# Attention pipeline for few keys: query-row copies and the output take moved within the shared schedule, the take split by PSUM bank

A Trainium2 kernel in raw Bass, reviewed for correctness before it was run.

## The reference

~~~python
import numpy as np
import jax
import jax.numpy as jnp
def _softmax(x, axis=-1):
    return jax.nn.softmax(x, axis=axis)
def _gelu(x):
    return jax.nn.gelu(x, approximate=True)
def _silu(x):
    return jax.nn.silu(x)
def _sigmoid(x):
    return jax.nn.sigmoid(x)
def _layernorm(x, axis=-1, eps=1e-05):
    m = jnp.mean(x, axis=axis, keepdims=True)
    v = jnp.var(x, axis=axis, keepdims=True)
    return (x - m) / jnp.sqrt(v + eps)
def _scatter_add(tgt, idx, src, axis=0):
    return tgt.at[idx].add(src)
def _segment_sum(src, seg, n):
    return jax.ops.segment_sum(src, seg, n)
kernel_name = 'mk_adaln_ffn_d2_seqx_r4_2459a0'
def setup_inputs(seed: int=0):
    np.random.seed(seed)
    _w = jnp.asarray
    def _rec_inputs():
        import jax
        import jax.numpy as jnp
        _rk = jax.random.key(seed)
        x = -0.0002928 + 1 * jax.random.normal(jax.random.fold_in(_rk, 1), (2, 1024, 256), jnp.float32)
        _lenS = 1024 - jax.random.randint(jax.random.fold_in(_rk, 7), (2,), 0, max(1, 1024 // 4) + 1, jnp.int32)
        _lenS2 = 1024 - jax.random.randint(jax.random.fold_in(_rk, 8), (2,), 0, max(1, 1024 // 4) + 1, jnp.int32)
        itok_Sx32_0_1023 = jax.random.randint(jax.random.fold_in(_rk, 12), (1024, 32), 0, 256, jnp.int32)
        condB_uprev = -0.456674 + 0.753242 * jax.random.normal(jax.random.fold_in(_rk, 14), (2,), jnp.float32)
        itok_B_0_15 = jax.random.randint(jax.random.fold_in(_rk, 15), (2,), 0, 16, jnp.int32)
        _validS = jnp.arange(1024)[None, :] < _lenS[:, None]
        _validS2 = jnp.arange(1024)[None, :] < _lenS2[:, None]
        _causal = jnp.tril(jnp.ones((1024, 1024), dtype=bool))
        mask_SxS_bk0 = jnp.logical_not(jnp.broadcast_to(_validS[0:1, :], (1024, 1024)))
        mask_Sx32_bk1 = jnp.ones((1024, 32), dtype=bool)
        return (x, itok_Sx32_0_1023, condB_uprev, itok_B_0_15, mask_SxS_bk0, mask_Sx32_bk1)
    x, itok_Sx32_0_1023, condB_uprev, itok_B_0_15, mask_SxS_bk0, mask_Sx32_bk1 = _rec_inputs()
    def _L0_cond_setup():
        import jax, jax.numpy as jnp
        import numpy as np
        B, S, D, H = (4, 256, 256, 16)
        DH = D // H
        K_SPARSE = 32
        LAMBDA_MAX, ALPHA = (10.0, 5.0)
        SPARSE_THRESHOLD = 1.0
        key = jax.random.key(seed)
        ks = jax.random.split(key, 12)
        x = jax.random.normal(ks[0], (B, S, D), dtype=jnp.float32)
        prior_mask = jax.random.bernoulli(ks[1], 0.1, (S, S))
        prior_indices = jax.random.randint(ks[2], (S, K_SPARSE), 0, S)
        prior_index_mask = jax.random.bernoulli(ks[3], 0.9, (S, K_SPARSE))
        prior_index_mask = prior_index_mask.at[:, 0].set(True)
        u_prev = jax.random.normal(ks[4], (B, 1), dtype=jnp.float32)
        sc = 1.0 / np.sqrt(D)
        Wq = jax.random.normal(ks[5], (D, D), dtype=jnp.float32) * sc
        Wk = jax.random.normal(ks[6], (D, D), dtype=jnp.float32) * sc
        Wv = jax.random.normal(ks[7], (D, D), dtype=jnp.float32) * sc
        Wo = jax.random.normal(ks[8], (D, D), dtype=jnp.float32) * sc
        bq = jnp.zeros((D,), jnp.float32)
        bk = jnp.zeros((D,), jnp.float32)
        bv = jnp.zeros((D,), jnp.float32)
        bo = jnp.zeros((D,), jnp.float32)
        return {'x': x, 'prior_mask': prior_mask, 'prior_indices': prior_indices, 'prior_index_mask': prior_index_mask, 'u_prev': u_prev, 'Wq': Wq, 'bq': bq, 'Wk': Wk, 'bk': bk, 'Wv': Wv, 'bv': bv, 'Wo': Wo, 'bo': bo}
    _L0_cond_all = _L0_cond_setup()
    _L0_cond_in = {k: v for k, v in _L0_cond_all.items() if k in ('Wq', 'bq', 'Wk', 'bk', 'Wv', 'bv', 'Wo', 'bo')}
    del _L0_cond_all
    def _L0_ffn_setup():
        import jax, jax.numpy as jnp
        import numpy as np
        B, S, D = (4, 512, 256)
        N_EXPERTS, EXPERT_SIZE = (16, 64)
        WIDTH = N_EXPERTS * EXPERT_SIZE
        key = jax.random.key(seed)
        k_x, k_w1, k_w2, k_g = jax.random.split(key, 4)
        x = jax.random.normal(k_x, (B, S, D), dtype=jnp.float32)
        w1 = jax.random.normal(k_w1, (D, WIDTH), dtype=jnp.float32) / np.sqrt(D).astype(np.float32)
        b1 = jnp.zeros((WIDTH,), dtype=jnp.float32)
        w2 = jax.random.normal(k_w2, (WIDTH, D), dtype=jnp.float32) / np.sqrt(WIDTH).astype(np.float32)
        b2 = jnp.zeros((D,), dtype=jnp.float32)
        return {'x': x, 'w1': w1, 'b1': b1, 'w2': w2, 'b2': b2}
    _L0_ffn_all = _L0_ffn_setup()
    _L0_ffn_in = {k: v for k, v in _L0_ffn_all.items() if k in ('w1', 'b1', 'w2', 'b2')}
    del _L0_ffn_all
    def _L1_cond_setup():
        import jax, jax.numpy as jnp
        import numpy as np
        B, N, DIM = (32, 256, 256)
        HID = 1024
        PART = 64
        OUT = 256
        SHARED = OUT - PART
        E = 16
        key = jax.random.key(seed)
        ks = jax.random.split(key, 8)
        s = 0.02
        return {'x': jax.random.normal(ks[0], (B, N, DIM), dtype=jnp.float32), 'indices': jax.random.randint(ks[1], (B,), 0, E, dtype=jnp.int64), 'fc1_w': jax.random.normal(ks[2], (HID, DIM), dtype=jnp.float32) * s, 'fc1_b': jnp.zeros((HID,), dtype=jnp.float32), 'fc2_w': jax.random.normal(ks[3], (SHARED, HID), dtype=jnp.float32) * s, 'fc2_b': jnp.zeros((SHARED,), dtype=jnp.float32), 'experts_w': jax.random.normal(ks[4], (E, PART, HID), dtype=jnp.float32) * s, 'experts_b': jnp.zeros((E, PART), dtype=jnp.float32)}
    _L1_cond_all = _L1_cond_setup()
    _L1_cond_in = {k: v for k, v in _L1_cond_all.items() if k in ('fc1_w', 'fc1_b', 'fc2_w', 'fc2_b', 'experts_w', 'experts_b')}
    del _L1_cond_all
    def _L1_ffn_setup():
        import jax, jax.numpy as jnp
        import numpy as np
        K_TOP = 2
        key = jax.random.key(seed)
        k1, k2, k3 = jax.random.split(key, 3)
        B, S, H, E = (4, 512, 256, 8)
        hidden_states = jax.random.normal(k1, (B, S, H), dtype=jnp.float32)
        router_w = jax.random.normal(k2, (E, H), dtype=jnp.float32) * 0.02
        expert_weights = jax.random.normal(k3, (E, H, H), dtype=jnp.float32) * 0.02
        return {'hidden_states': hidden_states, 'router_w': router_w, 'expert_weights': expert_weights}
    _L1_ffn_all = _L1_ffn_setup()
    _L1_ffn_in = {k: v for k, v in _L1_ffn_all.items() if k in ('router_w', 'expert_weights')}
    del _L1_ffn_all
    return {'x': x, 'itok_Sx32_0_1023': itok_Sx32_0_1023, 'condB_uprev': condB_uprev, 'itok_B_0_15': itok_B_0_15, 'mask_SxS_bk0': mask_SxS_bk0, 'mask_Sx32_bk1': mask_Sx32_bk1, 'L0_cond_Wq': _L0_cond_in['Wq'], 'L0_cond_bq': _L0_cond_in['bq'], 'L0_cond_Wk': _L0_cond_in['Wk'], 'L0_cond_bk': _L0_cond_in['bk'], 'L0_cond_Wv': _L0_cond_in['Wv'], 'L0_cond_bv': _L0_cond_in['bv'], 'L0_cond_Wo': _L0_cond_in['Wo'], 'L0_cond_bo': _L0_cond_in['bo'], 'L0_ffn_w1': _L0_ffn_in['w1'], 'L0_ffn_b1': _L0_ffn_in['b1'], 'L0_ffn_w2': _L0_ffn_in['w2'], 'L0_ffn_b2': _L0_ffn_in['b2'], 'L1_cond_fc1_w': _L1_cond_in['fc1_w'], 'L1_cond_fc1_b': _L1_cond_in['fc1_b'], 'L1_cond_fc2_w': _L1_cond_in['fc2_w'], 'L1_cond_fc2_b': _L1_cond_in['fc2_b'], 'L1_cond_experts_w': _L1_cond_in['experts_w'], 'L1_cond_experts_b': _L1_cond_in['experts_b'], 'L1_ffn_router_w': _L1_ffn_in['router_w'], 'L1_ffn_expert_weights': _L1_ffn_in['expert_weights']}
def reference(x, itok_Sx32_0_1023, condB_uprev, itok_B_0_15, mask_SxS_bk0, mask_Sx32_bk1, L0_cond_Wq, L0_cond_bq, L0_cond_Wk, L0_cond_bk, L0_cond_Wv, L0_cond_bv, L0_cond_Wo, L0_cond_bo, L0_ffn_w1, L0_ffn_b1, L0_ffn_w2, L0_ffn_b2, L1_cond_fc1_w, L1_cond_fc1_b, L1_cond_fc2_w, L1_cond_fc2_b, L1_cond_experts_w, L1_cond_experts_b, L1_ffn_router_w, L1_ffn_expert_weights):
    import jax
    import jax.numpy as jnp
    def _L0_cond_ref(x, prior_mask, prior_indices, prior_index_mask, u_prev, Wq, bq, Wk, bk, Wv, bv, Wo, bo):
        import jax, jax.numpy as jnp
        import numpy as np
        B, S, D, H = (4, 256, 256, 16)
        DH = D // H
        K_SPARSE = 32
        LAMBDA_MAX, ALPHA = (10.0, 5.0)
        SPARSE_THRESHOLD = 1.0
        Bb, Ss, Dd = x.shape
        scale = 1.0 / jnp.sqrt(jnp.asarray(DH, x.dtype))
        def proj(W, b):
            return (x @ W.T + b).reshape(Bb, Ss, H, DH).transpose(0, 2, 1, 3)
        Q, K, V = (proj(Wq, bq), proj(Wk, bk), proj(Wv, bv))
        lam = LAMBDA_MAX * jnp.exp(-ALPHA * u_prev.reshape(Bb))
        use_sparse = lam >= SPARSE_THRESHOLD
        scores = jnp.einsum('bhqd,bhkd->bhqk', Q, K) * scale
        prior_bias = jnp.where(prior_mask[:Ss, :Ss], 0.0, -1.0).astype(x.dtype)
        bias = lam[:, None, None, None] * prior_bias[None, None]
        dense_out = jnp.einsum('bhqk,bhkd->bhqd', jax.nn.softmax(scores + bias, axis=-1), V)
        idx = prior_indices[:Ss]
        Kg = K[:, :, idx]
        Vg = V[:, :, idx]
        s_scores = jnp.einsum('bhsd,bhskd->bhsk', Q, Kg) * scale
        s_scores = jnp.where(prior_index_mask[:Ss][None, None], s_scores, jnp.asarray(-jnp.inf, x.dtype))
        sparse_out = jnp.einsum('bhsk,bhskd->bhsd', jax.nn.softmax(s_scores, axis=-1), Vg)
        out = jnp.where(use_sparse[:, None, None, None], sparse_out, dense_out)
        out = out.transpose(0, 2, 1, 3).reshape(Bb, Ss, Dd)
        return out @ Wo.T + bo
    def _L0_ffn_ref(x, w1, b1, w2, b2):
        import jax, jax.numpy as jnp
        import numpy as np
        B, S, D = (4, 512, 256)
        N_EXPERTS, EXPERT_SIZE = (16, 64)
        WIDTH = N_EXPERTS * EXPERT_SIZE
        h = jax.nn.relu(jnp.einsum('bsd,dw->bsw', x, w1) + b1)
        return jnp.einsum('bsw,wd->bsd', h, w2) + b2
    def _L1_cond_ref(x, indices, fc1_w, fc1_b, fc2_w, fc2_b, experts_w, experts_b):
        import jax, jax.numpy as jnp
        import numpy as np
        B, N, DIM = (32, 256, 256)
        HID = 1024
        PART = 64
        OUT = 256
        SHARED = OUT - PART
        E = 16
        h = jax.nn.gelu(jnp.einsum('bnd,hd->bnh', x, fc1_w) + fc1_b, approximate=False)
        shared = jnp.einsum('bnh,sh->bns', h, fc2_w) + fc2_b
        We = experts_w[indices]
        be = experts_b[indices]
        expert_x = jnp.einsum('bnh,bph->bnp', h, We) + be[:, None, :]
        return jnp.concatenate([shared, expert_x], axis=-1)
    def _L1_ffn_ref(hidden_states, router_w, expert_weights):
        import jax, jax.numpy as jnp
        import numpy as np
        K_TOP = 2
        B, S, H = hidden_states.shape
        x = hidden_states.reshape(-1, H)
        logits = x @ router_w.T
        probs = jax.nn.softmax(logits, axis=-1)
        topk_vals, topk_idx = jax.lax.top_k(probs, K_TOP)
        topk_w = topk_vals / (topk_vals.sum(-1, keepdims=True) + 1e-06)
        expert_out = jnp.einsum('nh,eho->eno', x, expert_weights)
        combined = jnp.take_along_axis(expert_out.transpose(1, 0, 2), topk_idx[:, :, None], axis=1)
        combined = combined.transpose(1, 0, 2)
        remap_bias = jnp.take_along_axis(probs, topk_idx, axis=1).T[:, :, None]
        weights = topk_w.T[:, :, None]
        out = ((combined + remap_bias) * weights).sum(axis=0)
        return out.reshape(B, S, H)
    x = x + _L0_ffn_ref(_L0_cond_ref(x, mask_SxS_bk0, itok_Sx32_0_1023, mask_Sx32_bk1, condB_uprev[:, None], L0_cond_Wq, L0_cond_bq, L0_cond_Wk, L0_cond_bk, L0_cond_Wv, L0_cond_bv, L0_cond_Wo, L0_cond_bo), L0_ffn_w1, L0_ffn_b1, L0_ffn_w2, L0_ffn_b2)
    x = x + _L1_ffn_ref(_L1_cond_ref(x, itok_B_0_15, L1_cond_fc1_w, L1_cond_fc1_b, L1_cond_fc2_w, L1_cond_fc2_b, L1_cond_experts_w, L1_cond_experts_b), L1_ffn_router_w, L1_ffn_expert_weights)
    return x
_drawn_inputs = setup_inputs
def setup_inputs(seed=0):
    import zlib
    import numpy as np
    out = dict(_drawn_inputs(seed))
    spreads = {'L0_cond_bq': (0.0, 0.504),
     'L0_cond_bk': (0.0, 0.8),
     'L0_cond_bv': (0.0, 0.1),
     'L0_cond_bo': (0.0, 0.1),
     'L0_ffn_b1': (0.0, 0.1),
     'L0_ffn_b2': (0.0, 0.1),
     'L1_cond_fc1_b': (0.0, 0.417),
     'L1_cond_fc2_b': (0.0, 0.1),
     'L1_cond_experts_b': (0.0, 0.374)}
    factors = {'L1_cond_experts_w': 2.67}
    for name, (base, spread) in spreads.items():
        noise = np.random.default_rng([zlib.crc32(name.encode()), seed]).standard_normal(out[name].shape)
        drawn = base * np.exp(spread * noise) if base else spread * noise
        out[name] = jnp.asarray(drawn.astype(out[name].dtype))
    for name, factor in factors.items():
        out[name] = (out[name] * factor).astype(out[name].dtype)
    return out
~~~

## The kernel before

This version passed the check below.

Parts that the change does not touch are left out, as marked.

~~~python
import concourse.bass as bass
from concourse import mybir
from contextlib import ExitStack
import numpy as np
F32 = mybir.dt.float32
F32R = mybir.dt.float32r
F16 = mybir.dt.float16
BF16 = mybir.dt.bfloat16
I32 = mybir.dt.int32
U8 = mybir.dt.uint8
U32 = mybir.dt.uint32
ALU = mybir.AluOpType
ACT = mybir.ActivationFunctionType
AX = mybir.AxisListType
P = 128
B, S, D, H = 2, 1024, 256, 16
DH = D // H
K_SPARSE = 32
N = B * S
KD = D // P
WIDTH = 1024
KW = WIDTH // P
SHARED = 192
PART = D - SHARED
NE = 8
HG = 4
GROUPS = H // HG
AUG = 64
QB = 4
VW = 32
VC = DH + 1
FEW_KEYS = 256
LAMBDA_MAX, ALPHA = 10.0, 5.0
SCALE = 1.0 / 4.0
BIG = 1.0e30
FMAX = 3.0e38
QC = 512
CHUNKS = N // QC
UNITS = B * GROUPS
JOBS = 8
OF_POOL = (3, 8, 13, 18, 23, 28)
OF_ACT = (4, 10, 16, 22, 27)
NUMBER = {"_pool": len(OF_POOL), "_act": len(OF_ACT), "_dve": K_SPARSE - len(OF_POOL) - len(OF_ACT)}
AHEAD_AT = (1, 1, 4, 6)
LAG = 12
C_ID, C_HM, C_E8, C_KEY, C_SUM, C_END = 0, 128, 136, 144, 152, 184
NT, NQ = FEW_KEYS // P, S // P
STEPS = 8
KEY_SETS = FEW_KEYS // 32
EQ_RING = 8
HALF = NQ // 2
FILLS = 2 * UNITS
SLOTS = 3
LEAD, SPLIT = 4, 6
PROJ_FROM = 3
ADD_AFTER = (1, 2, 4, 5, 7)
LOGGED = (3, 7)
# ... lines 58 to 74 left out
def bass_adaln_ffn(nc, io, out):
    ctx = ExitStack()
    with ctx:
        def sb(name, shape, dt, at=ctx):
            return at.enter_context(nc.sbuf_tensor(name, shape, dt))
        def sem(name):
            return ctx.enter_context(nc.semaphore(name))
# ... lines 82 to 90 left out
        psG = ctx.enter_context(nc.psum_tensor("psG", [P, 2, 512], F32))
        psS = ctx.enter_context(nc.psum_tensor("psS", [P, 2, 512], F32))
        psO = ctx.enter_context(nc.psum_tensor("psO", [P, 2, 512], F32))
        psM = ctx.enter_context(nc.psum_tensor("psM", [P, 2, 512], F32))
        RING = [psG[:, 0, :], psG[:, 1, :], psS[:, 0, :], psS[:, 1, :]]
# ... lines 96 to 98 left out
        QG = sb("QG", [P, 2, S], F32R, actx)
# ... lines 100 to 108 left out
        L = {k: sem("ld_" + k) for k in ("cst", "ramp", "x0", "x1", "wqkv", "bqkv", "idx", "entries", "u", "small", "cols", "mask")}
        s = {k: sem(k) for k in ("consts_ready", "idx_ready", "lam_exp", "self_setup", "greatest", "greatest_full",
                                 "flag_ready", "attention_done")}
        ATTENTION_SEMS = (
# ... lines 113 to 117 left out
            "s_prob", "qa_copied",
            "pv_done", "ot_out", "on_full", "on_out", "recip", "at_full",
            "at_out", "shift_hi", "shift_ready", "eq_ready_dve", "eq_used_dve", "eq_ready_pool", "eq_used_pool",
            "eq_ready_act", "eq_used_act")
        FEW_SEMS = (
# ... lines 123 to 125 left out
            "q_hi", "q_lo", "g_scores", "g_max", "qa_full", "qat_out", "s_scores", "s_exp", "s_prob",
            "pv_done", "ot_out", "on_full", "recip", "on_out", "at_full", "at_out")
        def setup_dve(dve):
            dve.wait_ge(L["idx"], 32)
# ... lines 130 to 165 left out
        class Few:
            dense = False
            def __init__(self, at):
# ... lines 169 to 179 left out
                self.Qa = sb("few_Qa", [P, SLOTS, HALF, HG, AUG], F32R, at)
                self.OTs = sb("few_OTs", [P, S], F32, at)
                self.An = sb("few_An", [P, NQ, P], F32, at)
                self.rden = sb("few_rden", [P, NQ, HG], F32, at)
# ... lines 184 to 201 left out
                    for j in (2 * k + 2, 2 * k + 3):
                        if j < STEPS:
                            yield "spread", j
                    if PROJ_FROM <= k < STEPS - 1:
                        for j in range(len(ADD_AFTER)):
                            yield "project", (k - PROJ_FROM) * len(ADD_AFTER) + j
                    if k == STEPS - 1:
                        yield "guard_keys", 0
                        yield "fill", 0
                    yield "count", k
                yield "counted", 0
                yield "turn_counts", 0
                yield "turn_counts", 1
                yield "logs", 0
            def due(self):
                n_jobs = UNITS * JOBS
                for t in range(-LEAD, n_jobs + LAG + 20):
                    n = t - LAG
                    if t > -LEAD and (t + LEAD) % JOBS == 0 and (t + LEAD) // JOBS < UNITS:
                        yield "guard_keys", (t + LEAD) // JOBS
                    if (t + 3) % HALF == 0 and 1 <= (t + 3) // HALF < FILLS:
                        yield "fill", (t + 3) // HALF
                    if (n + SPLIT) % JOBS == 0 and 0 <= (n + SPLIT) // JOBS < UNITS:
                        yield "split_keys", (n + SPLIT) // JOBS
                    for tt in range(NT):
                        ahead = n + LEAD - tt
                        if ahead % JOBS == 0 and 0 <= ahead // JOBS < UNITS:
                            yield "score_keys", ahead // JOBS * NT + tt
                    if 0 <= n < n_jobs:
                        yield "score", n
                    if 0 <= t < n_jobs:
                        yield "guard", t
                    if 1 <= n <= n_jobs and (n - 1) % JOBS not in LOGGED:
                        yield "weigh", n - 1
                    if t >= 4 and t % 2 == 0 and (t - 4) // 2 < n_jobs // 2:
                        yield "query_rows", (t - 4) // 2
                    for half in range(2):
                        after = n - 6 - half
                        if after >= 0 and after % HG == 0 and after // HG < 2 * UNITS:
                            yield f"values{half}", after // HG
                    if n >= 11 and (n - 11) % JOBS == 0 and (n - 11) // JOBS < UNITS:
                        yield "take", (n - 11) // JOBS
                    if n >= 13 and (n - 13) % JOBS == 0 and (n - 13) // JOBS < UNITS:
                        yield "norm", (n - 13) // JOBS
                    if n >= 23 and (n - 23) % (2 * JOBS) == 0 and (n - 23) // (2 * JOBS) < UNITS // 2:
                        yield "turn", (n - 23) // (2 * JOBS)
                    if t == n_jobs - 4:
                        yield "first_input", 0
                    for j, after in enumerate(AHEAD_AT):
                        if n - n_jobs == after:
                            yield "ahead", j
            def guard_bank(self, i):
                if i > LAG:
                    return psG, i - 1
                return (psS if i % 2 else psG), i - 2
            def spread_bank(self, k):
                return psM if k % 2 else psO
            def queries(self, b, pair):
                return Qn[:, b, pair * S:(pair + 1) * S].rearrange("p (t e) -> p t e", e=P)
            def query_halves(self, f):
                u, half = divmod(f, 2)
                b, g = divmod(u, GROUPS)
                q = self.queries(b, g // 2)[:, half * HALF:(half + 1) * HALF, (g % 2) * HG * DH:(g % 2 + 1) * HG * DH]
                return q.rearrange("p t (h d) -> p t h d", d=DH), self.Qa[:, f % SLOTS, :, :, :]
            def misc_order(self):
                order = []
                for what, i in [*self.opening(), *self.due()]:
                    if what == "guard_keys" and i % 2 == 0:
                        order += [("qg_out", i), ("qg_out", i + 1), ("kt_out", i // 2)]
                    if what == "score_keys":
                        order.append(("kp_out", i))
                    if what == "query_rows":
                        order.append(("qat_out", i))
                    if what == "norm":
                        order += [("on_out", 2 * i), ("on_out", 2 * i + 1)]
                    if what == "turn":
                        order += [("at_out", 2 * i), ("at_out", 2 * i + 1)]
                return order
# ... lines 280 to 328 left out
            def tensor(self, pe):
# ... lines 330 to 337 left out
                PROJ = [psO[:, 0, :], psO[:, 1, :], psM[:, 0, :], psM[:, 1, :]]
# ... lines 339 to 341 left out
                for what, i in self.opening():
# ... lines 343 to 384 left out
                    if what == "turn_counts":
                        pe.wait_ge(self.s["w_out"], NT)
                        if i:
                            pe.wait_ge(self.s["neg_out"], i)
                        flat = psO[:, :, :].rearrange("p a b -> p (a b)")
                        for m in range(HALF):
                            for tt in range(NT):
# ... lines 392 to 396 left out
                for what, i in self.due():
# ... lines 398 to 405 left out
                    if what == "score_keys":
# ... lines 407 to 411 left out
                        mm.then_inc(self.s["ka_full"], 1)
                    if what == "query_rows":
                        pe.wait_ge(self.s["q_lo"], i // 2 + 1)
                        pe.wait_ge(self.s["g_max"], 4 * (i + 1))
# ... lines 416 to 435 left out
                            mm = nc.tensor.matmul(o, self.identb[:, :],
                                                  Mneg[:, None, st * FEW_KEYS:(st + 1) * FEW_KEYS].to_broadcast([P, 2, FEW_KEYS]),
                                                  start=False, stop=True)
                            mm.then_inc(self.s["g_scores"], 1)
                    if what == "score":
                        r, j = divmod(i % JOBS, HG)
                        logged = i % JOBS in LOGGED
                        pe.wait_ge(self.s["kp_out"], (u + 1) * NT)
                        pe.wait_ge(self.s["qat_out"], (u + 1) * NQ // 2)
                        if logged:
                            pe.wait_ge(self.s["log_lo"], 1)
                        for f in range(2):
                            if i == 0:
                                pe.wait_ge(self.s["g_max"], 2 * LAG)
                            else:
                                pe.wait_ge(self.s["s_exp"], 2 * (i - 1) + f + 1)
                            q = slice(512 * f, 512 * f + 512)
                            mm = nc.tensor.matmul(psS[:, f, :], self.KP[:, u % 2, j, r * P:r * P + P],
                                                  self.QAT[:, u % 2, j // 2, q], start=True, stop=not logged)
                            if logged:
                                nc.tensor.matmul(psS[:, f, :], self.ident32[:, :], self.LL[:, r, q], start=False, stop=False)
                                mm = nc.tensor.matmul(psS[:, f, :], self.ident32[:, :], self.LH[:, r, q], start=False, stop=True)
                            mm.then_inc(self.s["s_scores"], 1)
                    if what in ("values0", "values1"):
                        part = int(what[-1])
                        u, r = divmod(i, 2)
                        b, g = divmod(u, GROUPS)
                        pe.wait_ge(self.s["s_exp"], 2 * HG * (i + 1))
                        pe.wait_ge(self.s["s_prob"], weighed_before(HG * (i + 1)))
                        if r == 0 and u:
                            pe.wait_ge(self.s["ot_out"], u)
                        for j in range(HG):
                            h = g * HG + j
                            mm = nc.tensor.matmul(
                                psO[VW * j:VW * j + VC, part, :],
                                self.VA[:, b, r, h * VC:h * VC + VC], Pr[:, HG * r + j, 512 * part:512 * part + 512],
                                start=(r == 0), stop=(r == NT - 1), tile_position=(0, VW * j))
                        if part:
                            mm.then_inc(self.s["pv_done"], 1)
                    if what == "norm":
                        pe.wait_ge(self.s["ot_out"], i + 1)
                        for k in range(2):
                            ps = misc("on_out", 2 * i + k)
                            for j in range(HALF):
                                mm = nc.tensor.transpose(ps[:, j * P:j * P + P],
                                                         self.OTs[:, (k * HALF + j) * P:(k * HALF + j + 1) * P], ident)
                            mm.then_inc(self.s["on_full"], 1)
                    if what == "turn":
                        pe.wait_ge(self.s["on_out"], (2 * i + 2) * 2)
                        for k in range(2):
                            ps = misc("at_out", 2 * i + k)
                            for j in range(HALF):
                                mm = nc.tensor.transpose(ps[:, j * P:j * P + P], self.An[:, k * HALF + j, :], ident)
                            mm.then_inc(self.s["at_full"], 1)
            def turn_keys(self, pe, misc, i):
                if i % 2:
                    return
                b, g = divmod(i, GROUPS)
                for k in range(2):
                    ps = misc("qg_out", i + k)
                    for j in range(HALF):
                        mm = nc.tensor.transpose(ps[:, j * P:j * P + P], self.queries(b, g // 2)[:, k * HALF + j, :], ident)
                    mm.then_inc(self.s["qg_full"], 1)
                ps = misc("kt_out", i // 2)
                for j in range(NT):
                    mm = nc.tensor.transpose(ps[:, j * P:j * P + P], self.Kn[:, b, j, (g // 2) * P:(g // 2) * P + P], ident)
                mm.then_inc(self.s["kt_full"], 1)
            def act(self, act):
                act.wait_ge(L["cst"], 16)
                nc.scalar.copy(self.identb[:, :], ident).then_inc(self.s["consts"], 1)
                nc.scalar.copy(self.ident32[:, :], ident).then_inc(self.s["consts"], 1)
                nc.scalar.copy(self.sum16[:, :], sum32).then_inc(self.s["consts"], 1)
                for what, i in [*self.opening(), *self.due()]:
                    u = i // JOBS
                    if what == "spread":
                        act.wait_ge(self.s["bc_full"], i + 1)
                        nc.scalar.copy(self.idxb[:, i, :],
                                       self.spread_bank(i)[:, :, :].rearrange("p a b -> p (a b)")).then_inc(self.s["bc_out"], 1)
                    if what == "counted":
                        for tt in range(NT):
                            act.wait_ge(self.s["eq_used"], STEPS * NT - NT + 1 + tt)
                            bank = psS if tt else psG
                            nc.scalar.copy(self.W[:, tt, :], bank[:, :, :].rearrange("p a b -> p (a b)")).then_inc(self.s["w_out"], 1)
                    if what == "logs":
                        act.wait_ge(self.s["atleast1"], 1)
                        nc.scalar.activation(self.logs, self.marks, ACT.Ln).then_inc(self.s["ln_out"], 1)
                        act.wait_ge(self.s["log_ready"], 1)
                        nc.scalar.copy(self.LH[:, :, :], self.logs).then_inc(self.s["log_hi"], 1)
                    if what == "fill":
                        if i == 0:
# ... lines 526 to 529 left out
                        q, qa = self.query_halves(i)
                        nc.scalar.copy(qa[:, :, :, 0:16], q)
                        nc.scalar.copy(qa[:, :, :, 16:32], q).then_inc(self.s["q_hi"], 1)
                    if what == "guard" and i % JOBS == 4 and i // JOBS < len(EARLY):
                        split_hi(act, EARLY[i // JOBS:i // JOBS + 1])
                    if what == "first_input":
                        act.wait_ge(self.s["at_out"], 2 * 2)
                        act.wait_ge(self.s["q_lo"], FILLS)
                        attention_hi(act, 0)
                    if what == "ahead":
                        if i == 0:
                            act.wait_ge(self.s["g_scores"], 2 * JOBS * UNITS)
                            act.wait_ge(L["cols"], 16)
                        dense_act(act, jobs[i:i + 1])
                    if what == "guard_keys" and i % 2 == 0:
                        if i >= 4:
                            act.wait_ge(self.s["g_scores"], 2 * JOBS * (i - 2))
                        for k in range(2):
                            act.wait_ge(self.s["qg_full"], i + k + 1)
                            nc.scalar.copy(QG[:, (i // 2) % 2, k * 512:k * 512 + 512],
                                           self.misc_bank("qg_out", i + k)).then_inc(self.s["qg_out"], 1)
                        if i:
                            act.wait_ge(self.s["kg_ready"], i)
                        act.wait_ge(self.s["kt_full"], i // 2 + 1)
                        nc.scalar.copy(self.KT[:, :], self.misc_bank("kt_out", i // 2)[:, 0:FEW_KEYS]).then_inc(self.s["kt_out"], 1)
                    if what == "score_keys":
                        u, tt = divmod(i, NT)
                        if u == 0:
                            act.wait_ge(self.s["cleared"], 4)
                        if u >= 2:
                            act.wait_ge(self.s["s_scores"], 2 * JOBS * (u - 1))
                        act.wait_ge(self.s["ka_full"], i + 1)
                        ps = self.misc_bank("kp_out", i)[:, 0:2 * P].rearrange("p (a t) -> p a t", t=P)
                        kp = self.KP[:, u % 2, :, tt * P:tt * P + P]
                        nc.scalar.copy(kp[0:AUG, 0::2, :], ps[0:AUG, :, :])
                        nc.scalar.copy(kp[AUG:P, 1::2, :], ps[AUG:P, :, :]).then_inc(self.s["kp_out"], 1)
                    if what == "query_rows":
                        u, st = divmod(2 * i, NQ)
                        act.wait_ge(self.s["qa_full"], i + 1)
                        if u >= 2 and st == 0:
                            act.wait_ge(self.s["s_scores"], 2 * JOBS * (u - 1))
                        ps = self.misc_bank("qat_out", i).rearrange("p (a t) -> p a t", t=2 * P)
                        nc.scalar.copy(self.QAT[:, u % 2, :, st * P:st * P + 2 * P], ps).then_inc(self.s["qat_out"], 1)
                    if what == "score":
                        if i == 0:
                            act.wait_ge(self.s["log_lo"], 1)
                        if i >= JOBS:
                            act.wait_ge(self.s["pv_done"], (i - JOBS) // HG + 1)
                        for f in range(2):
                            act.wait_ge(self.s["s_scores"], 2 * i + f + 1)
                            nc.scalar.activation(Pr[:, i % JOBS, 512 * f:512 * f + 512], psS[:, f, :],
                                                 ACT.Exp, scale=SCALE).then_inc(self.s["s_exp"], 1)
                    if what == "take":
                        act.wait_ge(self.s["pv_done"], 2 * (i + 1))
                        if i:
                            act.wait_ge(self.s["on_full"], i * 2)
                        nc.scalar.copy(self.OTs[:, :], psO[:, :, :].rearrange("p a b -> p (a b)")).then_inc(self.s["ot_out"], 1)
                    if what == "turn":
                        b, half = divmod(i, GROUPS // 2)
                        for k in range(2):
                            n = 2 * i + k
                            act.wait_ge(self.s["at_full"], n + 1)
                            t0 = b * S + k * 512
                            last = n == UNITS - 1
                            nc.scalar.copy(attT[:, half, t0:t0 + 512], self.misc_bank("at_out", n)).then_inc(
                                *((s["attention_done"], 1) if last else (self.s["at_out"], 1)))
            def vector(self, dve):
                tiles = list(self.projected_tiles())
                va = self.VA[:, :, :, :].rearrange("p b t (h w) -> p (b t) h w", w=VC)
                PROJ = [psO[:, 0, :], psO[:, 1, :], psM[:, 0, :], psM[:, 1, :]]
                nc.vector.memset(va[:, :, :, DH:VC], 1.0).then_inc(self.s["ones"], 1)
                def projected(n):
                    dve.wait_ge(self.s["proj_full"], n + 1)
                    if n == 0:
                        dve.wait_ge(L["bqkv"], 16)
                    ps = PROJ[n % 4]
                    is_q, b, tt = tiles[n]
                    if is_q:
                        q = Qn[:, b, :].rearrange("p (g t e) -> p g t e", g=GROUPS // 2, t=NQ)[:, :, tt, :]
                        nc.vector.tensor_tensor(q, ps[:, 0:D].rearrange("p (g e) -> p g e", e=P),
                                                bqkv[:, 0:D].rearrange("p (g e) -> p g e", e=P),
                                                ALU.add).then_inc(self.s["proj_out"], 1)
                    else:
                        nc.vector.tensor_tensor(self.Kn[:, b, tt, :], ps[:, 0:D], bqkv[:, D:2 * D],
                                                ALU.add).then_inc(self.s["kv_out"], 1)
                        nc.vector.tensor_tensor(va[:, b * NT + tt, :, 0:DH], ps[:, D:2 * D].rearrange("p (h d) -> p h d", d=DH),
                                                bqkv[:, 2 * D:3 * D].rearrange("p (h d) -> p h d", d=DH),
                                                ALU.add).then_inc(self.s["proj_out"], 1)
                for what, i in self.opening():
# ... lines 619 to 629 left out
                    if what == "turn_counts":
                        dve.wait_ge(self.s["turned_full"], i + 1)
                        nc.vector.tensor_scalar(Mneg[:, i * S:(i + 1) * S], psO[:, :, :].rearrange("p a b -> p (a b)"),
                                                0.0, -BIG, ALU.is_equal, ALU.mult).then_inc(self.s["neg_out"], 1)
                        if i == 0:
# ... lines 635 to 642 left out
                for what, i in self.due():
# ... lines 644 to 658 left out
                    if what == "weigh":
# ... lines 660 to 662 left out
                        nc.vector.scalar_tensor_tensor(pr, pr, FMAX, self.W[:, r, :], ALU.min,
                                                       ALU.mult).then_inc(self.s["s_prob"], 1)
                    if what == "norm":
                        if i >= 2 and i % 2 == 0:
                            dve.wait_ge(self.s["at_full"], i // 2 * 2)
                        for k in range(2):
                            n = 2 * i + k
                            dve.wait_ge(self.s["on_full"], n + 1)
                            ps = self.misc_bank("on_out", n).rearrange("p (q h w) -> p q h w", h=HG, w=VW)
                            rd = self.rden[:, k * HALF:(k + 1) * HALF, :]
# ... lines 673 to 678 left out
        class Attention:
            def __init__(self, sh, tag, at):
# ... lines 681 to 690 left out
                self.QAT = sb("QAT" + tag, [P, 2, 2, sh.SQ], F32R, at)
                self.OTs = sb("OTs" + tag, [P, sh.SQ], F32, at)
                self.An = sb("An" + tag, [P, sh.NQ, P], F32, at)
                self.rden = sb("rden" + tag, [P, sh.NQ, HG], F32, at)
# ... lines 695 to 716 left out
            def bank_of_counts(self, m):
                return psO[:, :, :].rearrange("p a b -> p (a b)")
            def compare(self, eng, who, m, k, op):
                mine = [j for j in range(K_SPARSE) if self.lister(j) == who]
# ... lines 721 to 748 left out
            def due(self, c):
                sh = self.sh
                n_jobs = UNITS * JOBS
                for t in range(n_jobs + LAG + 20):
                    n = t - LAG
                    if t % JOBS == 0 and t // JOBS < UNITS:
                        yield "guard_keys", t // JOBS
                    if n % JOBS == 0 and 0 <= n // JOBS < UNITS:
                        yield "split_keys", n // JOBS
                        for tt in range(sh.NT):
                            yield "score_keys", n // JOBS * sh.NT + tt
                    if 0 <= n < n_jobs:
                        yield "score", n
                    if 0 <= t < n_jobs:
                        yield "guard", t
                    if 1 <= n <= n_jobs:
                        yield "weigh", n - 1
                    if t >= 3 and (t - 2) % sh.NBK == 0 and (t - 2) // sh.NBK - 1 < n_jobs // sh.NBK:
                        yield "query_rows", (t - 2) // sh.NBK - 1
                    for half in range(2):
                        after = n - 6 - half
                        if after >= 0 and after % HG == 0 and after // HG < 2 * UNITS:
                            yield f"values{half}", after // HG
                    if n >= 11 and (n - 11) % JOBS == 0 and (n - 11) // JOBS < UNITS:
                        yield "take", (n - 11) // JOBS
                    if n >= 13 and (n - 13) % JOBS == 0 and (n - 13) // JOBS < UNITS:
                        yield "norm", (n - 13) // JOBS
                    if n >= 23 and (n - 23) % (2 * JOBS) == 0 and (n - 23) // (2 * JOBS) < UNITS // 2:
                        yield "turn", (n - 23) // (2 * JOBS)
            def pool(self, pool):
                sh = self.sh
# ... lines 780 to 834 left out
            def tensor(self, pe):
# ... lines 836 to 859 left out
                for c in range(sh.NC):
                    u0 = c * UNITS
                    if c:
                        pe.wait_ge(self.s["ot_out"], u0)
                    for what, m, k in self.counting(c):
                        if what == "entry":
# ... lines 866 to 893 left out
                    for what, i in self.due(c):
# ... lines 895 to 963 left out
                        if what in ("values0", "values1"):
# ... lines 965 to 968 left out
                            if r == 0 and ug:
                                pe.wait_ge(self.s["ot_out"], ug)
                            part = int(what[-1])
                            for f in range(512 * part, 512 * part + 512, sh.CP):
# ... lines 973 to 981 left out
                        if what == "norm":
                            ug = u0 + i
                            pe.wait_ge(self.s["ot_out"], ug + 1)
                            for q4 in range(0, sh.NQ, sh.QP):
                                ps = misc("on_out", ug * (sh.NQ // sh.QP) + q4 // sh.QP)
                                for j in range(sh.QP):
                                    mm = nc.tensor.transpose(ps[:, j * P:j * P + P],
                                                             self.OTs[:, (q4 + j) * P:(q4 + j + 1) * P], ident)
                                mm.then_inc(self.s["on_full"], 1)
                        if what == "turn":
                            hg = u0 // 2 + i
# ... lines 993 to 998 left out
            def act(self, act):
# ... lines 1000 to 1005 left out
                for c in range(sh.NC):
# ... lines 1007 to 1019 left out
                    for what, i in self.due(c):
# ... lines 1021 to 1032 left out
                        if what == "guard_keys" and i % 2 == 0:
                            ug = u0 + i
                            half = ug // 2
                            if half >= 2:
                                act.wait_ge(self.s["g_scores"], 2 * JOBS * 2 * (half - 1))
                            for q4 in range(0, sh.NQ, sh.QP):
                                act.wait_ge(self.s["qg_full"], half * (sh.NQ // sh.QP) + q4 // sh.QP + 1)
                                nc.scalar.copy(self.QG[:, half % 2, q4 * P:(q4 + sh.QP) * P],
                                               misc()[:, 0:sh.QP * P]).then_inc(self.s["qg_out"], 1)
                            if ug:
                                act.wait_ge(self.s["kg_ready"], ug)
                            for t4 in range(0, sh.NT, sh.TP):
                                act.wait_ge(self.s["kt_full"], half * (sh.NT // sh.TP) + t4 // sh.TP + 1)
                                nc.scalar.copy(self.KT[:, t4 * P:(t4 + sh.TP) * P],
                                               misc()[:, 0:sh.TP * P]).then_inc(self.s["kt_out"], 1)
                        if what == "score_keys":
# ... lines 1049 to 1056 left out
                            nc.scalar.copy(kp[0:AUG, 0::2, :], ps[0:AUG, :, :])
                            nc.scalar.copy(kp[AUG:P, 1::2, :], ps[AUG:P, :, :]).then_inc(self.s["kp_out"], 1)
                        if what == "query_rows":
                            m = u0 * sh.NQ + i
# ... lines 1061 to 1064 left out
                            ps = misc()[:, 0:2 * P].rearrange("p (a t) -> p a t", t=P)
                            nc.scalar.copy(self.QAT[:, ug % 2, :, st * P:st * P + P], ps).then_inc(self.s["qat_out"], 1)
                        if what == "score":
                            n = u0 * JOBS + i
# ... lines 1069 to 1085 left out
                        if what == "take":
                            ug = u0 + i
                            act.wait_ge(self.s["pv_done"], 2 * (ug + 1))
                            if ug:
                                act.wait_ge(self.s["on_full"], ug * (sh.NQ // sh.QP))
                            nc.scalar.copy(self.OTs[:, :], psO[:, :, :].rearrange("p a b -> p (a b)")[:, 0:sh.SQ]
                                           ).then_inc(self.s["ot_out"], 1)
                        if what == "norm":
                            for q4 in range(0, sh.NQ, sh.QP):
                                misc()
                        if what == "turn":
                            hg = u0 // 2 + i
                            b, half = divmod(i, GROUPS // 2)
                            for q4 in range(0, sh.NQ, sh.QP):
# ... lines 1100 to 1102 left out
                                last = k == sh.NC * (UNITS // 2) * (sh.NQ // sh.QP) - 1
                                nc.scalar.copy(attT[:, half, t0:t0 + sh.QP * P], misc()[:, 0:sh.QP * P]).then_inc(
                                    *((s["attention_done"], 1) if last else (self.s["at_out"], 1)))
            def token_banks(self):
# ... lines 1107 to 1122 left out
            def vector(self, dve):
# ... lines 1124 to 1132 left out
                for b in range(B):
                    nc.vector.tensor_scalar(identm[:, b, :], ident, lam[:, 2, b:b + 1], None,
                                            ALU.mult).then_inc(self.s["consts_ready"], 1)
                nc.vector.memset(psO[:, :, :], 0.0).then_inc(self.s["zeroed"], 1)
                nc.vector.memset(va[:, :, :, DH:VC], 1.0).then_inc(self.s["zeroed"], 1)
                def projected(n):
# ... lines 1139 to 1153 left out
                for c in range(sh.NC):
# ... lines 1155 to 1175 left out
                    for what, i in self.due(c):
# ... lines 1177 to 1211 left out
                        if what == "norm":
# ... lines 1213 to 1215 left out
                            for q4 in range(0, sh.NQ, sh.QP):
                                k = ug * (sh.NQ // sh.QP) + q4 // sh.QP
                                dve.wait_ge(self.s["on_full"], k + 1)
                                ps = psM[:, banks[k] % 2, :][:, 0:sh.QP * P].rearrange("p (q h w) -> p q h w", h=HG, w=VW)
                                rd = self.rden[:, q4:q4 + sh.QP, :]
# ... lines 1221 to 1230 left out
        with ExitStack() as at:
# ... lines 1232 to 1235 left out
            W = sb("W", [P, 2048], F32, at)
# ... lines 1237 to 1251 left out
        V = sb("V", [P, 3, QC], F32)
# ... lines 1253 to 1300 left out
        LD = {k: sem(k) for k in ("ld_stage0", "ld_stage1", "w_hi", "w_lo0", "w_lo1", "ld_rw", "ld_residual")}
# ... lines 1302 to 1320 left out
        def split_hi(act, which):
            for i in which:
                act.wait_ge(LD[f"ld_stage{i % 2}"], load_values[i])
                hi = pieces[i][1][0]
                nc.scalar.copy(hi, staged[:, i % 2, 0:hi.shape[1]]).then_inc(LD["w_hi"], 1)
        def split_lo(engine, eng, which):
            for i in which:
# ... lines 1328 to 1331 left out
        EARLY, LATE = range(len(early)), range(len(early), len(pieces))
# ... lines 1333 to 1335 left out
        TT = QC // P
        ABANK = RING
        VBANK = [psO[:, 0, :], psO[:, 1, :], psM[:, 0, :], psM[:, 1, :]]
# ... lines 1339 to 1382 left out
        ALL = slice(None)
        def dense_tensor(pe, part):
            def bank(e, n):
                if n >= 4:
# ... lines 1387 to 1445 left out
        LATE_AT = (("h", 2), ("h", 3), ("h", 5), ("h", 6), ("y", 0), ("y", 0), ("gelu", 1), ("gelu", 4), ("c", 0))
        def late_at(stage, c, i):
            return [LATE[k] for k, at in enumerate(LATE_AT) if c == 0 and at == (stage, i)]
        def attention_hi(act, c):
            if c >= 2:
                act.wait_ge(d["v_full"], number["experts", c - 2, TT * 5 - 1] + 1)
            nc.scalar.copy(cT.hi[:, :, :], attT[:, :, c * QC:(c + 1) * QC]).then_inc(d["at_hi"], 1)
        def dense_act(act, part):
            for stage, c, i, e, n in part:
                ps = ABANK[n % 4]
# ... lines 1456 to 1487 left out
        def dense_pool(pool):
# ... lines 1489 to 1492 left out
            for c in range(2, CHUNKS):
                attention_lo(pool, c)
        def dense_vector(dve, part, links):
            nd = [links]
            def link(ins):
# ... lines 1498 to 1713 left out
_OUT = "out_dram"
# ... lines 1715 to 1723 left out
def kernel(x, itok_Sx32_0_1023, condB_uprev, itok_B_0_15, mask_SxS_bk0, mask_Sx32_bk1, L0_cond_Wq, L0_cond_bq,
# ... lines 1725 to 1740 left out
    A = np.asarray
# ... lines 1742 to 1771 left out
    io = {k: nc.dram_tensor(k + "_dram", v.shape, mybir.dt.from_np(v.dtype), kind="ExternalInput").ap()
          for k, v in arrays.items()}
    out = nc.dram_tensor(_OUT, (N, D), F32, kind="ExternalOutput").ap()
# ... lines 1775 to 1778 left out
~~~

## The change

The ScalarE work that does not feed the next exponential is moved behind the exponentials, so that they start sooner. The copy of transposed query rows gets its own event, `rows_out`, one step after TensorE fills the bank. The copy of the attention output out of `psO` is split into `take0` and `take1`, one bank each, so that TensorE can start the next unit's first half while the second is still being copied. `norm` and `turn` move one step later, and the `ot_out` and `on_full` thresholds are recounted per half.

~~~diff
--- before.py
+++ after.py
@@ -228,8 +228,14 @@
                         if ahead % JOBS == 0 and 0 <= ahead // JOBS < UNITS:
                             yield "score_keys", ahead // JOBS * NT + tt
                     if 0 <= n < n_jobs:
                         yield "score", n
+                    if t >= 5 and t % 2 == 1 and (t - 5) // 2 < n_jobs // 2:
+                        yield "rows_out", (t - 5) // 2
+                    for half in range(2):
+                        after = n - 12 - half
+                        if after >= 0 and after % JOBS == 0 and after // JOBS < UNITS:
+                            yield f"take{half}", after // JOBS
                     if 0 <= t < n_jobs:
                         yield "guard", t
                     if 1 <= n <= n_jobs and (n - 1) % JOBS not in LOGGED:
                         yield "weigh", n - 1
@@ -238,14 +244,12 @@
                     for half in range(2):
                         after = n - 6 - half
                         if after >= 0 and after % HG == 0 and after // HG < 2 * UNITS:
                             yield f"values{half}", after // HG
-                    if n >= 11 and (n - 11) % JOBS == 0 and (n - 11) // JOBS < UNITS:
-                        yield "take", (n - 11) // JOBS
-                    if n >= 13 and (n - 13) % JOBS == 0 and (n - 13) // JOBS < UNITS:
-                        yield "norm", (n - 13) // JOBS
-                    if n >= 23 and (n - 23) % (2 * JOBS) == 0 and (n - 23) // (2 * JOBS) < UNITS // 2:
-                        yield "turn", (n - 23) // (2 * JOBS)
+                    if n >= 14 and (n - 14) % JOBS == 0 and (n - 14) // JOBS < UNITS:
+                        yield "norm", (n - 14) // JOBS
+                    if n >= 24 and (n - 24) % (2 * JOBS) == 0 and (n - 24) // (2 * JOBS) < UNITS // 2:
+                        yield "turn", (n - 24) // (2 * JOBS)
                     if t == n_jobs - 4:
                         yield "first_input", 0
                     for j, after in enumerate(AHEAD_AT):
                         if n - n_jobs == after:
@@ -462,9 +466,9 @@
                         b, g = divmod(u, GROUPS)
                         pe.wait_ge(self.s["s_exp"], 2 * HG * (i + 1))
                         pe.wait_ge(self.s["s_prob"], weighed_before(HG * (i + 1)))
                         if r == 0 and u:
-                            pe.wait_ge(self.s["ot_out"], u)
+                            pe.wait_ge(self.s["ot_out"], 2 * u - 1 + part)
                         for j in range(HG):
                             h = g * HG + j
                             mm = nc.tensor.matmul(
                                 psO[VW * j:VW * j + VC, part, :],
@@ -472,10 +476,10 @@
                                 start=(r == 0), stop=(r == NT - 1), tile_position=(0, VW * j))
                         if part:
                             mm.then_inc(self.s["pv_done"], 1)
                     if what == "norm":
-                        pe.wait_ge(self.s["ot_out"], i + 1)
                         for k in range(2):
+                            pe.wait_ge(self.s["ot_out"], 2 * i + k + 1)
                             ps = misc("on_out", 2 * i + k)
                             for j in range(HALF):
                                 mm = nc.tensor.transpose(ps[:, j * P:j * P + P],
                                                          self.OTs[:, (k * HALF + j) * P:(k * HALF + j + 1) * P], ident)
@@ -562,9 +566,9 @@
                         ps = self.misc_bank("kp_out", i)[:, 0:2 * P].rearrange("p (a t) -> p a t", t=P)
                         kp = self.KP[:, u % 2, :, tt * P:tt * P + P]
                         nc.scalar.copy(kp[0:AUG, 0::2, :], ps[0:AUG, :, :])
                         nc.scalar.copy(kp[AUG:P, 1::2, :], ps[AUG:P, :, :]).then_inc(self.s["kp_out"], 1)
-                    if what == "query_rows":
+                    if what == "rows_out":
                         u, st = divmod(2 * i, NQ)
                         act.wait_ge(self.s["qa_full"], i + 1)
                         if u >= 2 and st == 0:
                             act.wait_ge(self.s["s_scores"], 2 * JOBS * (u - 1))
@@ -578,13 +582,14 @@
                         for f in range(2):
                             act.wait_ge(self.s["s_scores"], 2 * i + f + 1)
                             nc.scalar.activation(Pr[:, i % JOBS, 512 * f:512 * f + 512], psS[:, f, :],
                                                  ACT.Exp, scale=SCALE).then_inc(self.s["s_exp"], 1)
-                    if what == "take":
+                    if what in ("take0", "take1"):
+                        half = int(what[-1])
                         act.wait_ge(self.s["pv_done"], 2 * (i + 1))
                         if i:
-                            act.wait_ge(self.s["on_full"], i * 2)
-                        nc.scalar.copy(self.OTs[:, :], psO[:, :, :].rearrange("p a b -> p (a b)")).then_inc(self.s["ot_out"], 1)
+                            act.wait_ge(self.s["on_full"], i * 2 - 1 + half)
+                        nc.scalar.copy(self.OTs[:, 512 * half:512 * half + 512], psO[:, half, :]).then_inc(self.s["ot_out"], 1)
                     if what == "turn":
                         b, half = divmod(i, GROUPS // 2)
                         for k in range(2):
                             n = 2 * i + k
~~~

## The check

The check is the build for the chip, then a run in the instruction-level simulator with its race detector on. The run must end, and the outputs must be finite and agree with the reference within bounds. The ways it can end:

A. it passes
B. a data race: two accesses to the same memory (SBUF, PSUM or DRAM) that nothing orders, a PSUM bank conflict among them
C. a semaphore race: a wait that different increments can meet, or an increment or clear that is not ordered with a wait and can change what the wait sees
D. deadlock or hang: instructions wait on each other for ever, whether the build finds the cycle, the simulator stops, or the run times out
E. NaN or inf turns up in an output or on the way
F. wrong values: finite, but they differ from the reference by more than the check allows
G. a read of memory that was never written or still holds another tile's data, or an access out of bounds
H. the build refuses the kernel: no space, an operand or instruction that the hardware rules do not allow, or a check of the builder such as low-precision accumulation
I. the chip stops the program with an error

## The review, before the run

Every engine walks the same `due()` list. A wait is therefore safe only if the other engine's matching increment does not lie behind something the waiting engine has yet to do.

**Split take, counts.** `ot_out` now rises by two per unit.
- `values{part}` of unit u waits for `2 * u - 1 + part`. That is 2u-1 after `take0` of u-1 and 2u after `take1`, which is correct.
- `norm` waits for `2 * i + k + 1`, which is correct per half of `OTs`.
- `take{half}` waits for `on_full` at `i * 2 - 1 + half`, which is the transpose of the same half of the previous unit.
- `pv_done` rises only on part 1. TensorE issues part 0 of r=1 earlier and completes in order, so `2 * (i + 1)` covers both banks.
- ScalarE reading `psO[:, 1, :]` while TensorE writes `psO[:, 0, :]` uses different banks, so there is no conflict.

**Rows into QAT.** `score` of unit u starts at t=12+8u and needs `qat_out` at 4(u+1). The last such `rows_out` is at t=11+8u, so it arrives in time. The reuse wait `2 * JOBS * (u - 1)` concerns earlier jobs and is safe.

**End of schedule.** t runs to 95, so n reaches 83. The last `rows_out` is at t=67, `take1` at n=69, `norm` at n=70 and `turn` at n=72. All are emitted.

**Misc banks in psM.** This is the place to trust least. `misc_order()` still places `qat_out` at `query_rows`, where TensorE fills the bank. ScalarE now empties it at `rows_out`, one iteration later and after that iteration's `score`. `psM` has two banks and every misc item takes one. The body of `misc` is not shown. To reuse a bank safely it must wait until the item two places earlier has been copied out.

The old `norm` came at n=13+8u, so t was odd. The old `turn` came at n=23+16i, also odd t. `query_rows` comes only at even t and was emptied in its own event, so nothing crossed.

The new `norm` comes at n=14+8u, t=26+8u, which is even. It sits after `query_rows` in the same iteration. For u=0, t=26, n=14:
- TensorE runs `score` 14, `guard` 26, `query_rows` 11, `values0` 2 and `norm` 0.
- The misc order is `("qat_out", 11), ("on_out", 0), ("on_out", 1)`.
- The third item takes the bank of the first, so the k=1 half of `norm` 0 waits for `qat_out` >= 12.
- ScalarE gives the twelfth `qat_out` in `rows_out` 11, at t=27.
- In that iteration `yield "score", n` with n=15 precedes `rows_out`, and ScalarE waits there for `s_scores` >= `2 * i + f + 1` = 31.
- TensorE issues `score` 15 only at t=27, after the `norm` in which it is stuck.

TensorE waits for `qat_out` and ScalarE waits for `s_scores`, and neither can move. Sequencer waits do not reorder, so this is a cycle. `turn` at t=36 and t=52, also even and after `query_rows`, has the same pattern.

Earlier misc uses close without a cycle:
- `score_keys` tt=1 at t≡1 mod 8 waits for the tt=0 item, which is emptied in its own event.
- `guard_keys` at t=12 waits for `qat_out` 3, emptied at t=11 before any scores exist.
- `query_rows` at t=18 waits for `rows_out` 6 at t=17.

The stall at t=26 is thus the first one. Both takes of unit 0 (t=24 and 25) finish before it.

**Numerics and reads.** The same values are copied in halves with unchanged shapes and dtypes. `OTs` halves are written before they are transposed. There are no new uninitialised reads.

The remaining doubt is the hidden body of `misc`. A bank choice other than alternation could break the cycle.

A 0.07, B 0.03, C 0.01, D 0.86, E 0.005, F 0.01, G 0.005, H 0.005, I 0.005.

Forecast: D.

## The result

The version deadlocked.

~~~text
DeadlockException: Deadlock detected!
simulate(): machine quiescent with 21 timeline(s) still parked — deadlock:
  core 0 I-137: parked on SemWait { wait: SyncWait { sync_type: semaphore, id: 218, ant_name: Some("w_lo1"), wait_mode: sem_ge_imm, wait_value: Some(2), wait_reg: None }, receive_overhead_ns: 0 }
  core 0 I-15980: parked on SemWait { wait: SyncWait { sync_type: semaphore, id: 154, ant_name: Some("few_s_scores"), wait_mode: sem_ge_imm, wait_value: Some(31), wait_reg: None }, receive_overhead_ns: 8 }
  core 0 I-15982: parked on DeviceAcquire { device: Engine { engine: Activation, component: WAIT_STAGE }, role: OTHER, parts: DeviceParts { mask: 65535, mode: 0 } }
  core 0 I-15984: parked on DeviceAcquire { device: Engine { engine: Activation, component: WAIT_STAGE }, role: OTHER, parts: DeviceParts { mask: 65535, mode: 0 } }
  core 0 I-15986: parked on DeviceAcquire { device: Engine { engine: Activation, component: WAIT_STAGE }, role: OTHER, parts: DeviceParts { mask: 65535, mode: 0 } }
  core 0 I-20392: parked on SemWait { wait: SyncWait { sync_type: semaphore, id: 159, ant_name: Some("few_on_full"), wait_mode: sem_ge_imm, wait_value: Some(2), wait_reg: None }, receive_overhead_ns: 7 }
  core 0 I-20394: parked on DeviceAcquire { device: Engine { engine: DVE, component: WAIT_STAGE }, role: OTHER, parts: DeviceParts { mask: 65535, mode: 0 } }
  core 0 I-20396: parked on DeviceAcquire { device: Engine { engine: DVE, component: WAIT_STAGE }, role: OTHER, parts: DeviceParts { mask: 65535, mode: 0 } }
  core 0 I-20398: parked on DeviceAcquire { device: Engine { engine: DVE, component: WAIT_STAGE }, role: OTHER, parts: DeviceParts { mask: 65535, mode: 0 } }
  core 0 I-20400: parked on DeviceAcquire { device: Engine { engine: DVE, component: WAIT_STAGE }, role: OTHER, parts: DeviceParts { mask: 65535, mode: 0 } }
  core 0 I-20402: parked on DeviceAcquire { device: Engine { engine: DVE, component: WAIT_STAGE }, role: OTHER, parts: DeviceParts { mask: 65535, mode: 0 } }
  core 0 I-290: parked on SemWait { wait: SyncWait { sync_type: semaphore, id: 142, ant_name: Some("few_kt_out"), wait_mode: sem_ge_imm, wait_value: Some(3), wait_reg: None }, receive_overhead_ns: 8 }
  core 0 I-3179: parked on DeviceAcquire { device: Engine { engine: PE, component: WAIT_STAGE }, role: OTHER, parts: DeviceParts { mask: 65535, mode: 0 } }
  core 0 I-3179: parked on SemWait { wait: SyncWait { sync_type: semaphore, id: 153, ant_name: Some("few_qat_out"), wait_mode: sem_ge_imm, wait_value: Some(12), wait_reg: None }, receive_overhead_ns: 29 }
[cut]
~~~

## The repair

A later version passed the same check. Against the failing version:

~~~diff
--- before.py
+++ after.py
@@ -239,22 +239,22 @@
                         yield "guard", t
                     if 1 <= n <= n_jobs and (n - 1) % JOBS not in LOGGED:
                         yield "weigh", n - 1
                     if t >= 4 and t % 2 == 0 and (t - 4) // 2 < n_jobs // 2:
                         yield "query_rows", (t - 4) // 2
                     for half in range(2):
                         after = n - 6 - half
                         if after >= 0 and after % HG == 0 and after // HG < 2 * UNITS:
                             yield f"values{half}", after // HG
-                    if n >= 14 and (n - 14) % JOBS == 0 and (n - 14) // JOBS < UNITS:
-                        yield "norm", (n - 14) // JOBS
-                    if n >= 24 and (n - 24) % (2 * JOBS) == 0 and (n - 24) // (2 * JOBS) < UNITS // 2:
-                        yield "turn", (n - 24) // (2 * JOBS)
+                    if n >= 15 and (n - 15) % JOBS == 0 and (n - 15) // JOBS < UNITS:
+                        yield "norm", (n - 15) // JOBS
+                    if n >= 25 and (n - 25) % (2 * JOBS) == 0 and (n - 25) // (2 * JOBS) < UNITS // 2:
+                        yield "turn", (n - 25) // (2 * JOBS)
                     if t == n_jobs - 4:
                         yield "first_input", 0
                     for j, after in enumerate(AHEAD_AT):
                         if n - n_jobs == after:
                             yield "ahead", j
             def guard_bank(self, i):
                 if i > LAG:
                     return psG, i - 1
                 return (psS if i % 2 else psG), i - 2
~~~

## Why

The fault is where the new `norm` meets the new `rows_out`. `yield "rows_out", (t - 5) // 2` makes ScalarE empty a query-row bank one trip after TensorE fills it in `query_rows`, and behind that later trip's `score`. The condition `n >= 14 and (n - 14) % JOBS == 0` puts `norm` on an even t and, as long as `query_rows` still comes (to t=66), in the trip of a `query_rows` and after it. `norm` needs two `psM` banks, and `misc_order()` lists them directly behind that `qat_out`.

Code order around the first meeting, with n = t - 12:
- TensorE at t=26: `score` 14, `guard` 26, `query_rows` 11, `values0` 2, `norm` 0 with k=0, then `norm` 0 with k=1. At t=27 comes `score` 15.
- ScalarE at t=26: `score` 14. At t=27: `score` 15, then `rows_out` 11.

The list entries are `qat_out` 11, `on_out` 0, `on_out` 1. With two banks in turn, the k=1 half of `norm` 0 reuses the bank of `qat_out` 11. It therefore waits for the twelfth `qat_out`. `rows_out` 10 at t=25 gave the eleventh, and only `rows_out` 11 gives the twelfth.

Ahead of that, ScalarE stands in `score` 15, which waits for `2 * i + f + 1` = 31 on `s_scores`. TensorE has given 30, through `score` 14. The 31st lies behind the `norm` where it is stopped. Each engine needs what the other holds behind its own wait.

The tool message agrees: `few_s_scores` with `wait_value: Some(31)`, `few_qat_out` with `Some(12)`, and `few_on_full` with `Some(2)`. The last is the vector engine waiting for the k=1 half of `norm` 0.

The value 12 alone would be ambiguous, because `score` 16 also waits for `(u + 1) * NQ // 2` = 12 with u=2. But `score` 16 follows `score` 15 on TensorE, and the 31st score was never given. That leaves `norm` 0.

The wait for `few_kt_out` 3 is a consequence. The third `kt_out` comes from `guard_keys` 4 at t=28, which the stopped ScalarE never reaches. The `w_lo1` waiter cannot be placed, since the lines that raise it are left out, and the list is cut.

The repair changes only the conditions and indices of `norm` and `turn`, from 14 to 15 and from 24 to 25. `norm` now falls at t=27+8u and `turn` at t=37+16i, all odd, while `query_rows` comes only at even t.

At t=27 TensorE now issues `score` 15 before `norm` 0. ScalarE gets its 31st and 32nd scores, runs `rows_out` 11 and gives the twelfth `qat_out`. The k=1 wait is then met. The cycle is gone rather than hidden, because no wait was dropped or lowered.

By the same count, the `norm` lines cure the stall that was seen. The `turn` lines prevent a like one: at t=36 `turn` 0 with k=1 would need the bank of `qat_out` 16, which `rows_out` empties at t=37 behind `score` 25. The failing run never got that far, and neither pair of lines was run alone.

The split take, its `ot_out` and `on_full` counts and `rows_out` itself stay as they were in the version that passes, so the check finds no fault in them by themselves. The body of `misc` is not shown. That it alternates between the two banks of `psM` is inferred from the value 12 and from the fit of the counts.

## On a chip

By the code, a chip would hang too: the cycle is built from semaphore waits in two fixed instruction streams and depends on no timing. The Trainium skill's page "Debugging Trainium Hangs" names an unsatisfiable set of semaphore waits as a usual cause of a kernel hang. No chip run is shown.

## The review in hindsight

The review was right, and its decisive step was to treat moving the copy out of `query_rows` as a change to the `psM` ring, although `misc_order()` was untouched. It then compared parities: the old `norm` on odd t, the new one on even t behind `query_rows`. Writing out t=26 and t=27 for both engines gave the two values that the tool later printed, 12 on `qat_out` and 31 on `s_scores`.

It also closed the split take by counting, which the repaired version bears out by keeping those lines unchanged. Its one open point, the hidden body of `misc`, was stated as such. It gave the threshold of `score` as 4(u+1) without remarking that this makes 12 for `score` 16 too, but its forecast did not rest on that.

## What to carry to other kernels

When the step that frees a shared bank moves later in a schedule, list the ring's users in order again and find, for each reuse, the event that now frees its bank. Then place the waiter and that event in each engine's own code order. If the freeing event sits behind a wait for work that the waiter issues only afterwards, the two engines stop for ever. Shifting other events by one step can create such a meeting through parity alone, so check every event that takes a bank in the same trip as a fill.
